# A change to a kernel

A Trainium2 kernel in Tile for eight cores. Each change is traced through the code before it is run; then its result is given, and at the end why.

## The inputs

From the reference program:

~~~python
kernel_name = 'mk_adaln_d1_jaxref_r8_c41acb'
~~~

The reference program's inputs, by name, type and shape, before any split over the cores:

~~~text
L0_attn_x: bfloat16 [16, 256, 128]
L0_attn_Wk: bfloat16 [128, 128]
L0_attn_Wq: bfloat16 [128, 128]
L0_attn_Wv: bfloat16 [128, 128]
L0_ffn_gate_w: bfloat16 [64, 128]
L0_ffn_gate_bias: bfloat16 [64]
L0_ffn_eg_w: bfloat16 [64, 64, 128]
L0_ffn_eu_w: bfloat16 [64, 64, 128]
L0_ffn_ed_w: bfloat16 [64, 128, 64]
L0_ffn_sg_w: bfloat16 [128, 128]
L0_ffn_su_w: bfloat16 [128, 128]
L0_ffn_sd_w: bfloat16 [128, 128]
L0_c: bfloat16 [16, 128]
L0_wmod: bfloat16 [128, 768]
~~~

## The kernel

This version passes the check below.

~~~python
import concourse.bass as bass
from concourse import mybir
BF = mybir.dt.bfloat16
F32 = mybir.dt.float32
I32 = mybir.dt.int32
ALU = mybir.AluOpType
ACT = mybir.ActivationFunctionType
AX = mybir.AxisListType
ET = mybir.EngineType
RG = [list(range(8))]
STATIC_PAIRS = 12
DIRECT_PAIRS = 2
def input_shard_spec():
    eight = ("core_a", "core_b", "hbm")
    return {
        "L0_attn_x": (eight, None, None),
        "L0_c": (eight, None),
        "L0_ffn_eg_w": (eight, None, None),
        "L0_ffn_eu_w": (eight, None, None),
        "L0_ffn_ed_w": (eight, None, None),
    }
def kernel(tc, ins, outs):
    nc = tc.nc
    with (
        nc.allow_low_precision("bf16 matmul operands"),
        nc.allow_non_contiguous_dma("small strided loads"),
        tc.tile_pool(name="const", bufs=1) as cp,
        tc.tile_pool(name="w", bufs=1) as wp,
        tc.tile_pool(name="act", bufs=1) as ap,
        tc.tile_pool(name="work", bufs=3) as kp,
        tc.tile_pool(name="ps", bufs=2, space=bass.MemoryType.PSUM) as ps,
        tc.manual_schedule(),
    ):
        body(tc, nc, ins, outs, cp, wp, ap, kp, ps)
def body(tc, nc, ins, outs, cp, wp, ap, kp, ps):
    every = wp.tile([128, 64, 2, 64], BF, name="every")
    everyd = wp.tile([64, 64, 128], BF, name="everyd")
    oall = [ap.tile([128, 8, 2, 128], BF, name=f"oall{b}") for b in range(2)]
    with tc.collective(replica_groups=RG, shared_outs=[every[:], everyd[:], oall[0][:], oall[1][:]], sems=4) as cc:
        program(tc, nc, ins, outs, cp, wp, ap, kp, ps, cc, every, everyd, oall)
def program(tc, nc, ins, outs, cp, wp, ap, kp, ps, cc, every, everyd, oall):
    out = outs[0]
    x = ins["L0_attn_x"]
    sm_scale = 128.0 ** -0.5
    V, S, P, T, G = nc.vector, nc.scalar, nc.sync, nc.tensor, nc.gpsimd
    def tp():
        return ps.tile([128, 4, 128], BF, tag="tp", name="tp")
    def mm(tag="mm", bufs=2):
        return ps.tile([128, 512], F32, tag=tag, name=tag, bufs=bufs)
    def warm(n, tag="mm2"):
        scratch = mm(tag)
        for _ in range(n):
            T.matmul(scratch[:], lhsT=ident[:], rhs=wmod[:, 0:512], start=True, stop=True)
    xb = ap.tile([128, 4, 128], BF, name="xb")
    wqk = cp.tile([128, 2, 128], BF, name="wqk")
    wv = cp.tile([128, 128], BF, name="wv")
    cT = cp.tile([128, 2], BF, name="cT")
    wmod = cp.tile([128, 768], BF, name="wmod")
    egn = wp.tile([128, 4, 128], BF, name="egn")
    eun = wp.tile([128, 4, 128], BF, name="eun")
    edn = wp.tile([128, 8, 64], BF, name="edn")
    edp = wp.tile([128, 8, 64], BF, name="edp")
    shn = cp.tile([128, 3, 128], BF, name="shn")
    gwn = cp.tile([64, 128], BF, name="gwn")
    gbias = cp.tile([128, 64], BF, name="gbias")
    edv = ins["L0_ffn_ed_w"][:, :, :].rearrange("e h i -> h e i")
    P.dma_start(out=xb[:, 0:2, :], in_=x[0].rearrange("(p h) d -> p h d", h=2))
    S.dma_start(out=cT[:], in_=ins["L0_c"][:, :].rearrange("b d -> d b"))
    P.dma_start(out=xb[:, 2:4, :], in_=x[1].rearrange("(p h) d -> p h d", h=2))
    S.dma_start(out=wmod[:], in_=ins["L0_wmod"][:, :])
    P.dma_start(out=wqk[:, 0, :], in_=ins["L0_attn_Wq"][:, :])
    P.dma_start(out=wqk[:, 1, :], in_=ins["L0_attn_Wk"][:, :])
    P.dma_start(out=egn[:], in_=ins["L0_ffn_eg_w"][:, :, :].flatten_outer_dims().rearrange("(p q) h -> p q h", q=4))
    P.dma_start(out=eun[:], in_=ins["L0_ffn_eu_w"][:, :, :].flatten_outer_dims().rearrange("(p q) h -> p q h", q=4))
    P.dma_start(out=edn[:], in_=edv)
    P.dma_start(out=gwn[:], in_=ins["L0_ffn_gate_w"][:, :])
    P.dma_start(out=wv[:], in_=ins["L0_attn_Wv"][:, :])
    P.dma_start(out=gbias[:], in_=ins["L0_ffn_gate_bias"][:].unsqueeze(0).to_broadcast([128, 64]))
    P.dma_start(out=shn[:, 0, :], in_=ins["L0_ffn_sg_w"][:, :])
    P.dma_start(out=shn[:, 1, :], in_=ins["L0_ffn_su_w"][:, :])
    P.dma_start(out=shn[:, 2, :], in_=ins["L0_ffn_sd_w"][:, :])
    S.preload_act_table_set("natural_log_exp_and_others")
    ident = cp.tile([128, 128], BF, name="ident")
    identf = cp.tile([128, 128], F32, name="identf")
    cent = cp.tile([128, 128], F32, name="cent")
    mask = cp.tile([128, 128], BF, name="mask")
    eps = cp.tile([128, 1], F32, name="eps")
    tri = cp.tile([64, 64], BF, name="tri")
    onesb = cp.tile([128, 1], BF, name="onesb")
    evec = cp.tile([64, 1], BF, name="evec")
    iotas = cp.tile([64, 64], F32, name="iotas")
    PT = ap.tile([128, 2, 2, 256], BF, name="PT")
    Va = ap.tile([128, 4, 130], BF, name="Va")
    eall = wp.tile([64, 64, 64], BF, name="eall")
    eallf = eall[:].rearrange("e s i -> e (s i)")
    G.memset(eps[:], 1e-5)
    G.memset(ident[:], 0.0)
    G.affine_select(out=ident[:], in_=ident[:], compare_op=ALU.not_equal, fill=1.0, base=0, pattern=[[-1, 128]], channel_multiplier=1)
    G.memset(mask[:], 0.0)
    G.affine_select(out=mask[:], in_=mask[:], compare_op=ALU.is_ge, fill=-1e30, base=0, pattern=[[-1, 128]], channel_multiplier=1)
    G.memset(PT[:, :, 1, 0:128], 0.0)
    G.memset(Va[:, :, 128:130], 1.0)
    G.memset(cent[:], -1.0 / 128.0)
    G.affine_select(out=cent[:], in_=cent[:], compare_op=ALU.not_equal, fill=127.0 / 128.0, base=0, pattern=[[-1, 128]], channel_multiplier=1)
    G.tensor_copy(identf[:], ident[:])
    G.memset(onesb[:], 1.0)
    G.memset(tri[:], 0.0)
    G.affine_select(out=tri[:], in_=tri[:], compare_op=ALU.is_ge, fill=1.0, base=0, pattern=[[-1, 64]], channel_multiplier=1)
    G.affine_select(out=tri[:], in_=tri[:], compare_op=ALU.not_equal, fill=-64.0, base=0, pattern=[[-1, 64]], channel_multiplier=1)
    G.iota(iotas[:], pattern=[[1, 64]], base=-64, channel_multiplier=0, allow_small_or_imprecise_dtypes=True)
    G.iota(evec[:], pattern=[[0, 1]], base=0, channel_multiplier=1, allow_small_or_imprecise_dtypes=True)
    for q in range(2):
        G.tensor_copy(eall[:, 24 * q:24 + 40 * q, :], ident[0:64, 24 * q:24 + 40 * q].unsqueeze(2).to_broadcast([64, 24 + 16 * q, 64]))
        if q == 0:
            G.tensor_copy(edp[:].rearrange("h e (q p) -> h e q p", q=4), edn[:].rearrange("h e (p q) -> h e q p", q=4))
    def rstd(mv, b, rs):
        s = slice(2 * b, 2 * b + 2)
        S.activation(out=rs[:, s], in_=mv[:, s, 1], func=ACT.Ln, bias=eps[:])
        S.activation(out=rs[:, s], in_=rs[:, s], func=ACT.Exp, scale=-0.5)
    st1 = ap.tile([128, 4, 6], F32, name="st1")
    mv1 = ap.tile([128, 4, 2], F32, name="mv1")
    rs1 = ap.tile([128, 4], F32, name="rs1")
    nm1 = ap.tile([128, 4], F32, name="nm1")
    xn = ap.tile([128, 4, 128], BF, name="xn")
    th = cp.tile([128, 2], F32, name="th")
    sc2 = cp.tile([128, 2], F32, name="sc2")
    sres = cp.tile([128, 2], F32, name="sres")
    scT = cp.tile([128, 3, 2], BF, name="scT")
    wqkT = cp.tile([128, 2, 128], BF, name="wqkT")
    amat = cp.tile([128, 128], BF, name="amat")
    hT = ap.tile([128, 512], BF, name="hT")
    def normalize(j):
        V.tensor_scalar(out=xn[:, j, :], in0=xb[:, j, :], scalar1=mv1[:, j, 0:1], scalar2=rs1[:, j:j + 1], op0=ALU.subtract, op1=ALU.mult)
    S.activation(out=th[:], in_=cT[:], func=ACT.Exp, scale=-1.0)
    V.bn_stats(out=st1[:, 0, :], in_=xb[:, 0, :])
    V.bn_stats(out=st1[:, 1, :], in_=xb[:, 1, :])
    V.bn_aggr(out=mv1[:, 0, :], in_=st1[:, 0, :])
    V.bn_aggr(out=mv1[:, 1, :], in_=st1[:, 1, :])
    rstd(mv1, 0, rs1)
    V.bn_stats(out=st1[:, 2, :], in_=xb[:, 2, :])
    V.tensor_scalar(out=th[:], in0=th[:], scalar1=1.0, scalar2=None, op0=ALU.add)
    V.bn_stats(out=st1[:, 3, :], in_=xb[:, 3, :])
    V.reciprocal(sc2[:], th[:])
    V.bn_aggr(out=mv1[:, 2, :], in_=st1[:, 2, :])
    V.bn_aggr(out=mv1[:, 3, :], in_=st1[:, 3, :])
    V.tensor_tensor(out=sres[:], in0=sc2[:], in1=cT[:], op=ALU.mult)
    rstd(mv1, 1, rs1)
    normalize(0)
    V.tensor_copy(scT[:, 0, :], sres[:])
    normalize(1)
    V.tensor_tensor(out=sres[:], in0=sres[:], in1=scT[:, 0, :], op=ALU.subtract)
    V.scalar_tensor_tensor(out=nm1[:, 3:4], in0=mv1[:, 3:4, 0], scalar=-1.0, in1=rs1[:, 3:4], op0=ALU.mult, op1=ALU.mult)
    V.tensor_copy(scT[:, 1, :], sres[:])
    normalize(2)
    V.tensor_tensor(out=sres[:], in0=sres[:], in1=scT[:, 1, :], op=ALU.subtract)
    pwt = tp()
    T.transpose(pwt[:, 0, :], wqk[:, 0, :], ident[:])
    T.transpose(pwt[:, 1, :], wqk[:, 1, :], ident[:])
    S.copy(wqkT[:], pwt[:, 0:2, :])
    S.activation(out=xn[:, 3, :], in_=xb[:, 3, :], func=ACT.Identity, scale=rs1[:, 3:4], bias=nm1[:, 3:4])
    px = ps.tile([128, 4, 128], BF, tag="pf", name="px")
    px1 = ps.tile([128, 4, 128], BF, tag="pf", name="px1")
    for j in range(2):
        T.transpose(px[:, j, :], xn[:, j, :], ident[:])
    pm = mm()
    for k, j in enumerate((0, 1, 3, 4)):
        for q in range(2):
            T.matmul(pm[:, 2 * k:2 * k + 2], lhsT=wmod[:, 128 * j:128 * j + 128], rhs=scT[:, q, :], start=q == 0, stop=q == 1)
    modT = cp.tile([128, 4, 2], F32, name="modT")
    pmv = pm[:, 0:8].rearrange("d (j b) -> d j b", j=4)
    V.tensor_copy(modT[:, 0::2, :], pmv[:, 0::2, :])
    V.tensor_scalar(out=modT[:, 1::2, :], in0=pmv[:, 1::2, :], scalar1=1.0, scalar2=None, op0=ALU.add)
    V.tensor_copy(scT[:, 2, :], sres[:])
    pa = mm()
    T.matmul(pa[:, 0:128], lhsT=wqkT[:, 0, :], rhs=wqkT[:, 1, :], start=True, stop=True)
    S.activation(out=amat[:], in_=pa[:, 0:128], func=ACT.Copy, scale=sm_scale)
    for j in range(2):
        T.transpose(px1[:, j, :], xn[:, 2 + j, :], ident[:])
    V.tensor_scalar(out=hT[:, 0:256].rearrange("d (p h) -> d h p", h=2), in0=px[:, 0:2, :],
                    scalar1=modT[:, 1, 0:1], scalar2=modT[:, 0, 0:1], op0=ALU.mult, op1=ALU.add)
    S.activation(out=hT[:, 256:512].rearrange("d (p h) -> d h p", h=2), in_=px1[:, 0:2, :], func=ACT.Identity,
                 scale=modT[:, 1, 1:2], bias=modT[:, 0, 1:2])
    gates = cp.tile([128, 2, 256], F32, name="gates")
    gsg = cp.tile([128, 2, 256], F32, name="gsg")
    gabs = cp.tile([128, 2, 256], F32, name="gabs")
    def gate_rows(g):
        pg = mm()
        w = wmod[:, 128 * (2 + 3 * g):128 * (3 + 3 * g)]
        for b in range(2):
            for q in range(3):
                T.matmul(pg[:, 128 * b:128 * b + 128], lhsT=scT[:, q, b:b + 1].to_broadcast([128, 128]), rhs=w, start=q == 0, stop=q == 2)
        V.tensor_scalar(out=gsg[:, g, :], in0=pg[:, 0:256], scalar1=0.0, scalar2=0.5, op0=ALU.is_ge, op1=ALU.subtract)
        S.activation(out=gabs[:, g, :], in_=pg[:, 0:256], func=ACT.Abs, scale=2.0)
    def gate_clamp(g, eng):
        if eng is V:
            V.scalar_tensor_tensor(out=gates[:, g, :], in0=gabs[:, g, :], scalar=0.5, in1=gsg[:, g, :], op0=ALU.max, op1=ALU.mult)
        else:
            G.tensor_scalar(out=gabs[:, g, :], in0=gabs[:, g, :], scalar1=0.5, scalar2=None, op0=ALU.max)
            G.tensor_tensor(out=gates[:, g, :], in0=gabs[:, g, :], in1=gsg[:, g, :], op=ALU.mult)
    mine = wp.tile([128, 8, 2, 64], BF, name="mine")
    mined = wp.tile([64, 8, 128], BF, name="mined")
    pw = {}
    def up_turn(w):
        pw[w] = pt = tp()
        src = (egn, eun)[w]
        for q in range(4):
            T.transpose(pt[:, q, :], src[:, q, :], ident[:])
    def up_copy(w, eng):
        o = mine[:, :, w, :].rearrange("h e (q p) -> h q e p", q=4)
        i = pw[w][:, :, :].rearrange("h q (e p) -> h q e p", e=8)
        (V.tensor_copy if eng is V else S.copy)(o, i)
    def down_turn():
        pw["d"] = pt = tp()
        for k in range(4):
            T.transpose(pt[:, k, :], edp[:, 2 * k:2 * k + 2, :].rearrange("h e i -> h (e i)"), ident[:])
    def down_copy(g):
        V.tensor_copy(mined[:, g::2, :], pw["d"][64 * g:64 * g + 64, :, :])
    def gather_weights():
        cc.remote_dma_broadcast_einops(every[:].rearrange("p (r e) w i -> p r (e w i)", r=8), mine[:].rearrange("p e w i -> p (e w i)"), remote_sem=cc.sems[0], repeat="R p f -> S p R f")
        cc.remote_dma_broadcast_einops(everyd[:].rearrange("p (r e) h -> p r (e h)", r=8), mined[:].rearrange("p e h -> p (e h)"), remote_sem=cc.sems[1], repeat="R p f -> S p R f")
    GT = ap.tile([128, 512], BF, name="GT")
    mx = ap.tile([128, 4], F32, name="mx")
    Pm = ap.tile([128, 2, 384], BF, name="Pm")
    x1 = ap.tile([128, 4, 128], F32, name="x1")
    rsm = ap.tile([128, 4], F32, name="rsm")
    pS = {}
    pV = {}
    pO = {}
    def proj(b):
        t0 = 256 * b
        pG = mm("mm2", 2)
        T.matmul(pG[:, 0:256], lhsT=amat[:], rhs=hT[:, t0:t0 + 256], start=True, stop=True)
        S.copy(GT[:, t0:t0 + 256], pG[:, 0:256])
    def value(b):
        t0 = 256 * b
        pV[b] = p = mm()
        for k in range(2):
            T.matmul(p[:, 128 * k:128 * k + 128], lhsT=hT[:, t0 + 128 * k:t0 + 128 * k + 128], rhs=wv[:], start=True, stop=True)
    def value_copy(b):
        V.tensor_tensor(out=Va[:, 2 * b:2 * b + 2, 0:128], in0=pV[b][:, 0:256].rearrange("t (h d) -> t h d", h=2),
                        in1=gates[:, 0, 128 * b:128 * b + 128].unsqueeze(1).to_broadcast([128, 2, 128]), op=ALU.mult)
    def score(b):
        t0 = 256 * b
        tag = ("pf", "mm2")[b]
        s = pS[b, 0] = mm(tag, 2)
        T.matmul(s[:, 0:128], lhsT=ident[:], rhs=mask[:], start=True, stop=False)
        T.matmul(s[:, 0:128], lhsT=GT[:, t0:t0 + 128], rhs=hT[:, t0:t0 + 128], start=False, stop=True)
        s = pS[b, 1] = mm(tag, 2)
        T.matmul(s[:, 0:256], lhsT=GT[:, t0 + 128:t0 + 256], rhs=hT[:, t0:t0 + 256], start=True, stop=False)
        T.matmul(s[:, 128:256], lhsT=ident[:], rhs=mask[:], start=False, stop=True)
    def rowmax(b, i):
        j = 2 * b + i
        V.tensor_reduce(out=mx[:, j:j + 1], in_=pS[b, i][:, 0:128 + 128 * i], axis=AX.X, op=ALU.max, negate=True)
        S.activation(out=Pm[:, b, 128 * i:128 + 256 * i], in_=pS[b, i][:, 0:128 + 128 * i], func=ACT.Exp, bias=mx[:, j:j + 1])
    def turn(b):
        pt = tp()
        for k in range(3):
            T.transpose(pt[:, k, :], Pm[:, b, 128 * k:128 * k + 128], ident[:])
        S.copy(PT[:, b, 0, :], pt[:, 0:2, :].rearrange("m k n -> m (k n)"))
        S.copy(PT[:, b, 1, 128:256], pt[:, 2, :])
    def attend(b):
        for h in range(2):
            po = pO[b, h] = mm("pf", 2)
            for k in range(2):
                T.matmul(po[:, 0:129], lhsT=PT[:, b, k, h::2], rhs=Va[:, 2 * b + k, 0:129], start=k == 0, stop=k == 1)
    def residual(b):
        for h in range(2):
            V.reciprocal(rsm[:, 2 * b + h:2 * b + h + 1], pO[b, h][:, 128:129])
        for h in range(2):
            j = 2 * b + h
            V.scalar_tensor_tensor(out=x1[:, j, :], in0=pO[b, h][:, 0:128], scalar=rsm[:, j:j + 1], in1=xb[:, j, :], op0=ALU.mult, op1=ALU.add)
    biasb = cp.tile([128, 64], F32, name="biasb")
    gwT = cp.tile([128, 64], F32, name="gwT")
    gwb = cp.tile([128, 2, 64], F32, name="gwb")
    gwc = cp.tile([128, 2, 64], F32, name="gwc")
    lc = cp.tile([128, 2, 64], F32, name="lc")
    shT = cp.tile([128, 3, 128], BF, name="shT")
    def router_turn():
        pt = tp()
        T.transpose(pt[:, 0, 0:64], gwn[:], ident[0:64, 0:64])
        S.copy(gwT[:], pt[:, 0, 0:64])
        for b in range(2):
            G.tensor_scalar(out=gwb[:, b, :], in0=gwT[:], scalar1=modT[:, 3, b:b + 1], scalar2=None, op0=ALU.mult)
    def router_weights():
        pc = mm()
        T.matmul(pc[:, 0:128], lhsT=cent[:], rhs=gwb[:].rearrange("d b e -> d (b e)"), start=True, stop=True)
        for b in range(2):
            T.matmul(pc[:, 128 + 64 * b:192 + 64 * b], lhsT=modT[:, 2, b:b + 1].to_broadcast([128, 128]), rhs=gwT[:], start=True, stop=True)
        S.copy(gwc[:].rearrange("d b e -> d (b e)"), pc[:, 0:128])
        S.copy(lc[:].rearrange("d b e -> d (b e)"), pc[:, 128:256])
    st2 = ap.tile([128, 4, 6], F32, name="st2")
    mv2 = ap.tile([128, 4, 2], F32, name="mv2")
    rs2 = ap.tile([128, 4], F32, name="rs2")
    xn2 = ap.tile([128, 4, 128], BF, name="xn2")
    x1T = ap.tile([128, 512], F32, name="x1T")
    h2 = ap.tile([128, 512], BF, name="h2")
    lg = ap.tile([128, 4, 64], F32, name="lg")
    sg = ap.tile([128, 4, 64], F32, name="sg")
    pX = {}
    pL = {}
    def stats2(b):
        for j in (2 * b, 2 * b + 1):
            V.bn_stats(out=st2[:, j, :], in_=x1[:, j, :])
        for j in (2 * b, 2 * b + 1):
            V.bn_aggr(out=mv2[:, j, :], in_=st2[:, j, :])
        rstd(mv2, b, rs2)
    def x1_turn(b):
        pX[b] = p = mm()
        for j in range(2):
            T.transpose(p[:, 128 * j:128 * j + 128], x1[:, 2 * b + j, :], identf[:])
        S.copy(x1T[:, 256 * b:256 * b + 256], p[:, 0:256])
    def logits(b):
        pL[b] = p = mm("mm2", 2)
        for j in range(2):
            t = 2 * b + j
            T.matmul(p[:, 64 * j:64 * j + 64], lhsT=x1T[:, 128 * t:128 * t + 128], rhs=gwc[:, b, :], start=True, stop=True)
    def scale_logits(b):
        for j in (2 * b, 2 * b + 1):
            V.scalar_tensor_tensor(out=lg[:, j, :], in0=pL[b][:, 64 * (j % 2):64 * (j % 2) + 64], scalar=rs2[:, j:j + 1], in1=lc[:, b, :],
                                   op0=ALU.mult, op1=ALU.add)
        q = slice(2 * b, 2 * b + 2)
        S.activation(out=sg[:, q, :], in_=lg[:, q, :], func=ACT.Exp, scale=-1.0)
        S.activation(out=sg[:, q, :], in_=sg[:, q, :], func=ACT.Ln, bias=1.0)
        S.activation(out=sg[:, q, :], in_=sg[:, q, :], func=ACT.Exp, scale=-1.0)
    def norm2(b):
        for j in (2 * b, 2 * b + 1):
            G.tensor_scalar(out=xn2[:, j, :], in0=x1[:, j, :], scalar1=mv2[:, j, 0:1], scalar2=rs2[:, j:j + 1], op0=ALU.subtract, op1=ALU.mult)
    def norm2_turn(b):
        pt = tp()
        for j in range(2):
            T.transpose(pt[:, j, :], xn2[:, 2 * b + j, :], ident[:])
        S.activation(out=h2[:, 256 * b:256 * b + 256], in_=pt[:, 0:2, :].rearrange("d j t -> d (j t)"), func=ACT.Identity,
                     scale=modT[:, 3, b:b + 1], bias=modT[:, 2, b:b + 1])
    score2 = ap.tile([128, 4, 64], F32, name="score2")
    gmx = ap.tile([128, 4, 8], F32, name="gmx")
    gs = ap.tile([128, 4, 8], F32, name="gs")
    gm = ap.tile([128, 4, 8], F32, name="gm")
    ms = ap.tile([128, 4, 64], F32, name="ms")
    top = ap.tile([128, 4, 8], F32, name="top")
    ws = ap.tile([128, 4], F32, name="ws")
    rw = ap.tile([128, 4], F32, name="rw")
    sel = ap.tile([128, 4, 64], F32, name="sel")
    comb = ap.tile([128, 4, 64], BF, name="comb")
    def route(b):
        q = slice(2 * b, 2 * b + 2)
        js = (2 * b, 2 * b + 1)
        yield V.tensor_tensor(out=score2[:, q, :], in0=sg[:, q, :], in1=biasb[:].unsqueeze(1).to_broadcast([128, 2, 64]), op=ALU.add)
        yield V.tensor_reduce(out=gmx[:, q, :].rearrange("t j g -> t (j g)"), in_=score2[:, q, :].rearrange("t j (g e) -> t (j g) e", g=8),
                              axis=AX.X, op=ALU.max)
        for j in js:
            V.max(out=gs[:, j, :], in_=gmx[:, j, :])
        yield
        yield V.tensor_tensor(out=gm[:, q, :], in0=gmx[:, q, :], in1=gs[:, q, 3:4].to_broadcast([128, 2, 8]), op=ALU.is_ge)
        yield V.tensor_tensor(out=ms[:, q, :].rearrange("t j (g e) -> t (j g) e", g=8),
                              in0=score2[:, q, :].rearrange("t j (g e) -> t (j g) e", g=8),
                              in1=gm[:, q, :].rearrange("t j g -> t (j g)").unsqueeze(2).to_broadcast([128, 16, 8]), op=ALU.mult)
        for j in js:
            V.max(out=top[:, j, :], in_=ms[:, j, :])
        yield
        for j in js:
            V.scalar_tensor_tensor(out=sel[:, j, :], in0=ms[:, j, :], scalar=top[:, j, 5:6], in1=ms[:, j, :], op0=ALU.is_ge, op1=ALU.mult,
                                   accum_out=ws[:, j:j + 1])
        yield
        yield V.tensor_scalar(out=ws[:, q], in0=ws[:, q], scalar1=1e-8, scalar2=None, op0=ALU.add)
        yield V.reciprocal(rw[:, q], ws[:, q])
        yield V.tensor_tensor(out=comb[:, q, :], in0=sel[:, q, :], in1=rw[:, q].unsqueeze(2).to_broadcast([128, 2, 64]), op=ALU.mult)
    gate_rows(0)
    gate_clamp(0, V)
    proj(0)
    proj(1)
    up_turn(0)
    up_copy(0, V)
    score(0)
    rowmax(0, 0)
    rowmax(0, 1)
    up_turn(1)
    up_copy(1, V)
    score(1)
    value(0)
    value(1)
    value_copy(0)
    down_turn()
    turn(0)
    down_copy(0)
    rowmax(1, 0)
    rowmax(1, 1)
    down_copy(1)
    gather_weights()
    router_turn()
    attend(0)
    turn(1)
    value_copy(1)
    residual(0)
    router_weights()
    x1_turn(0)
    attend(1)
    stats2(0)
    residual(1)
    norm2(0)
    logits(0)
    warm(4, "pf")
    x1_turn(1)
    stats2(1)
    norm2(1)
    scale_logits(0)
    logits(1)
    warm(4, "pf")
    norm2_turn(0)
    V.tensor_copy(biasb[:], gbias[:])
    scale_logits(1)
    norm2_turn(1)
    gate_rows(1)
    warm(10, "pf")
    r0, r1 = route(0), route(1)
    next(r0)
    next(r0)
    gens = [r0, r1]
    while gens:
        for g in list(gens):
            if g is r1 and next(g, "end") == "end":
                gens.remove(g)
            elif g is r0 and next(g, "end") == "end":
                gens.remove(g)
    S.preload_act_table_set("silu_and_others")
    psh = tp()
    for k in range(3):
        T.transpose(psh[:, k, :], shn[:, k, :], ident[:])
    S.copy(shT[:], psh[:, 0:3, :])
    hsh = ap.tile([128, 512], BF, name="hsh")
    ush = ap.tile([128, 512], BF, name="ush")
    ssh = ap.tile([128, 512], BF, name="ssh")
    pF = [mm("pf", 2), mm("pf", 2)]
    def shared():
        pg = ps.tile([128, 512], F32, tag="tp", name="pg")
        T.matmul(pg[:], lhsT=shT[:, 0, :], rhs=h2[:], start=True, stop=True)
        pu = mm("mm2", 2)
        T.matmul(pu[:], lhsT=shT[:, 1, :], rhs=h2[:], start=True, stop=True)
        S.activation(out=ssh[:], in_=pg[:], func=ACT.Silu)
        S.copy(ush[:], pu[:])
        G.tensor_tensor(out=hsh[:], in0=ssh[:], in1=ush[:], op=ALU.mult)
    def shared_down():
        for j in range(4):
            T.matmul(pF[j // 2][:, 128 * (j % 2):128 * (j % 2) + 128], lhsT=hsh[:, 128 * j:128 * j + 128], rhs=shT[:, 2, :],
                     start=j % 2 == 0, stop=False, skip_group_check=True)
    shared()
    warm(2, "mm")
    pk = mm()
    flags = sel[:].bitcast(BF).rearrange("t j (e w) -> t j e w", w=2)
    for j in range(4):
        T.matmul(pk[0:64, 0:1], lhsT=flags[:, j, :, 1], rhs=onesb[:], start=j == 0, stop=j == 3)
    actb = ap.tile([64, 1], BF, name="actb")
    V.tensor_scalar(out=actb[:], in0=pk[0:64, 0:1], scalar1=0.0, scalar2=None, op0=ALU.is_gt)
    warm(2, "mm2")
    pq = mm()
    T.matmul(pq[0:64, 0:1], lhsT=tri[:], rhs=actb[:], start=True, stop=True)
    T.matmul(pq[0:1, 65:66], lhsT=actb[:], rhs=onesb[0:64, :], start=True, stop=True)
    slot = ap.tile([64, 64], BF, name="slot")
    V.tensor_scalar(out=slot[:], in0=iotas[:], scalar1=pq[0:64, 0:1], scalar2=None, op0=ALU.is_equal)
    warm(2, "mm2")
    pi = mm()
    T.matmul(pi[0:1, 0:64], lhsT=evec[:], rhs=slot[:], start=True, stop=True)
    idx = ap.tile([1, 64], I32, name="idx")
    cnt = ap.tile([1, 1], I32, name="cnt")
    V.tensor_copy(idx[:], pi[0:1, 0:64])
    V.tensor_copy(cnt[:], pq[0:1, 65:66])
    warm(2, "mm2")
    pt = tp()
    for j in range(4):
        T.transpose(pt[0:64, j, :], comb[:, j, :], ident[:])
    combT = ap.tile([64, 512], BF, name="combT")
    V.tensor_copy(combT[:], pt[0:64, :, :].rearrange("e j t -> e (j t)"))
    combC = ap.tile([64, 512], BF, name="combC")
    def compact():
        pc = mm()
        T.matmul(pc[0:64, :], lhsT=slot[:], rhs=combT[:], start=True, stop=True)
        S.copy(combC[:], pc[0:64, :])
    why = "slot numbers come from a product with iota 0..63"
    def copy_weights(gw, dw, vals, eng=None):
        for k in range(2):
            e = vals[k]
            G.tensor_copy(gw[:, :, 64 * k:64 * k + 64], every[:, bass.ds(e, 1), :, :].rearrange("h o w i -> h (o w) i"))
            (G.tensor_copy if k == 0 or eng is None else S.copy)(dw[64 * k:64 * k + 64, :], everyd[:, bass.ds(e, 1), :].rearrange("p o h -> p (o h)"))
    def front(gw, selw, cb=None):
        pg = ps.tile([128, 512], F32, tag="tp", name="pg")
        T.matmul(pg[:], lhsT=gw[:, 0, :], rhs=h2[:], start=True, stop=True)
        pu = mm("mm2", 2)
        T.matmul(pu[:], lhsT=gw[:, 1, :], rhs=h2[:], start=True, stop=True)
        if cb is None:
            pb = mm()
            T.matmul(pb[:], lhsT=selw, rhs=combC[:], start=True, stop=True)
        s = kp.tile([128, 512], BF, tag="s", name="s")
        S.activation(out=s[:], in_=pg[:], func=ACT.Silu)
        if cb is None:
            cbt = kp.tile([128, 512], BF, tag="cb", name="cb")
            S.copy(cbt[:], pb[:])
            cb = cbt[:]
        hp = kp.tile([128, 512], BF, tag="hp", name="hp")
        V.tensor_tensor(out=hp[:], in0=s[:], in1=pu[:], op=ALU.mult)
        hq = kp.tile([128, 512], BF, tag="hq", name="hq")
        V.tensor_tensor(out=hq[:], in0=hp[:], in1=cb, op=ALU.mult)
        return hq
    def back(hq, dw, last):
        for j in range(4):
            T.matmul(pF[j // 2][:, 128 * (j % 2):128 * (j % 2) + 128], lhsT=hq[:, 128 * j:128 * j + 128], rhs=dw[:],
                     start=False, stop=last, skip_group_check=True)
    cc.wait_inc(cc.sems[0], 16, acquire=[every[:]])
    cc.wait_inc(cc.sems[1], 16, acquire=[everyd[:]])
    _, ev = nc.values_load_multi_w_load_instructions(idx[0:1, 0:2 * STATIC_PAIRS], engines=[ET.Pool], min_val=0, max_val=63,
                                                     skip_runtime_bounds_check_because=why)
    shared_down()
    compact()
    warm(4, "mm2")
    cbx = ap.tile([128, STATIC_PAIRS, 512], BF, name="cbx")
    for p in range(DIRECT_PAIRS, STATIC_PAIRS):
        for k in range(2):
            P.dma_start(out=cbx[64 * k:64 * k + 64, p, :], in_=combC[2 * p + k:2 * p + k + 1, :].unsqueeze(1).to_broadcast([1, 64, 512]))
    pend = []
    for p in range(STATIC_PAIRS):
        gw = kp.tile([128, 2, 128], BF, tag="gw", name="gw", bufs=STATIC_PAIRS)
        dw = kp.tile([128, 128], BF, tag="dw", name="dw", bufs=STATIC_PAIRS)
        copy_weights(gw, dw, ev[2 * p:2 * p + 2])
        hq = front(gw, eallf[:, 128 * p:128 * p + 128], cbx[:, p, :] if p >= DIRECT_PAIRS else None)
        pend.append((hq, dw))
        if p >= 2:
            back(*pend[p - 2], False)
    gate_clamp(1, G)
    back(*pend[-2], False)
    back(*pend[-1], False)
    n = nc.values_load(cnt[0:1, 0:1], min_val=0, max_val=64, skip_runtime_bounds_check_because="a count of 64 flags")
    with tc.If(n > 2 * STATIC_PAIRS):
        with tc.For_i(2 * STATIC_PAIRS, n, 2) as i:
            _, ev2 = nc.values_load_multi_w_load_instructions(idx[0:1, bass.ds(i, 2)], engines=[ET.Pool], min_val=0, max_val=63,
                                                              skip_runtime_bounds_check_because=why)
            gw = kp.tile([128, 2, 128], BF, tag="gw", name="gw", bufs=STATIC_PAIRS)
            dw = kp.tile([128, 128], BF, tag="dw", name="dw", bufs=STATIC_PAIRS)
            copy_weights(gw, dw, ev2)
            hq = front(gw, eallf[:, bass.ds(64 * i, 128)])
            back(hq, dw, False)
    ob = [ap.tile([128, 2, 128], BF, name=f"ob{b}") for b in range(2)]
    ov = out[:, :, :].rearrange("(r b) (p h) d -> b p r (h d)", r=8, h=2)
    for b in range(2):
        t = kp.tile([128, 256], F32, tag="ot", name="ot")
        V.tensor_tensor(out=t[:], in0=pF[b][:, 0:256], in1=gates[:, 1, :].rearrange("p (b d) -> p b d", b=2)[:, b:b + 1, :].to_broadcast([128, 2, 128]), op=ALU.mult)
        V.tensor_tensor(out=ob[b][:], in0=t[:].rearrange("p (h d) -> p h d", h=2), in1=x1[:, 2 * b:2 * b + 2, :], op=ALU.add)
        cc.remote_dma_broadcast_einops(oall[b][:].rearrange("p r h d -> p r (h d)"), ob[b][:].rearrange("p h d -> p (h d)"),
                                       remote_sem=cc.sems[2 + b], repeat="R p f -> S p R f")
    for b in range(2):
        cc.wait_inc(cc.sems[2 + b], 16, acquire=[oall[b][:]])
        (P, S)[b].dma_start(out=ov[b], in_=oall[b][:].rearrange("p r h d -> p r (h d)"))
~~~

## The check

Each version is built for the chip and then run in the instruction-level simulator with its race detector on. The run must end, and the outputs must be finite and agree with the reference within bounds. A version can fail by a data race, a semaphore race, a deadlock, NaN or inf, wrong values, a read of memory that it has not written, or a refusal by the build. The simulator fills memory that was never written with NaN and refuses most reads of bytes that still belong to an earlier tile. Tile gives a tile its slot at its first write; tiles of one tag take their slots in the order in which the code first writes them, while other ready work may be reordered; a deadlock over slots is found when the kernel is built. The race detector takes semaphore waits and drains, with what follows from them, as order. Queue order serves between TensorE's matmuls and transposes, except in the row-tile case below; on another engine it does not order a compute instruction's write after an earlier compute instruction's read, whatever the distance. It also counts as data races, when nothing orders them, two engines on one PSUM bank and 32-partition quadrant, reads included; two matmuls from different row tiles of one tiling mode into one bank and quadrant; and two Pool instructions in which different Q7 cores both read or both write the same 16 partitions, the cores being counted from each operand's start partition. A wait on an engine's compute instruction covers its earlier compute instructions. Most reads of SBUF or PSUM bytes last written under another tensor's name are refused, padding included.

## Change 1, to the kernel above

~~~diff
--- before.py
+++ after.py
@@ -9,7 +9,7 @@
 ET = mybir.EngineType
 RG = [list(range(8))]
 STATIC_PAIRS = 12
-DIRECT_PAIRS = 2
+DIRECT_PAIRS = 4
 def input_shard_spec():
     eight = ("core_a", "core_b", "hbm")
     return {
@@ -91,8 +91,6 @@
     iotas = cp.tile([64, 64], F32, name="iotas")
     PT = ap.tile([128, 2, 2, 256], BF, name="PT")
     Va = ap.tile([128, 4, 130], BF, name="Va")
-    eall = wp.tile([64, 64, 64], BF, name="eall")
-    eallf = eall[:].rearrange("e s i -> e (s i)")
     G.memset(eps[:], 1e-5)
     G.memset(ident[:], 0.0)
     G.affine_select(out=ident[:], in_=ident[:], compare_op=ALU.not_equal, fill=1.0, base=0, pattern=[[-1, 128]], channel_multiplier=1)
@@ -109,10 +107,7 @@
     G.affine_select(out=tri[:], in_=tri[:], compare_op=ALU.not_equal, fill=-64.0, base=0, pattern=[[-1, 64]], channel_multiplier=1)
     G.iota(iotas[:], pattern=[[1, 64]], base=-64, channel_multiplier=0, allow_small_or_imprecise_dtypes=True)
     G.iota(evec[:], pattern=[[0, 1]], base=0, channel_multiplier=1, allow_small_or_imprecise_dtypes=True)
-    for q in range(2):
-        G.tensor_copy(eall[:, 24 * q:24 + 40 * q, :], ident[0:64, 24 * q:24 + 40 * q].unsqueeze(2).to_broadcast([64, 24 + 16 * q, 64]))
-        if q == 0:
-            G.tensor_copy(edp[:].rearrange("h e (q p) -> h e q p", q=4), edn[:].rearrange("h e (p q) -> h e q p", q=4))
+    G.tensor_copy(edp[:].rearrange("h e (q p) -> h e q p", q=4), edn[:].rearrange("h e (p q) -> h e q p", q=4))
     def rstd(mv, b, rs):
         s = slice(2 * b, 2 * b + 2)
         S.activation(out=rs[:, s], in_=mv[:, s, 1], func=ACT.Ln, bias=eps[:])
@@ -189,12 +184,13 @@
         for b in range(2):
             for q in range(3):
                 T.matmul(pg[:, 128 * b:128 * b + 128], lhsT=scT[:, q, b:b + 1].to_broadcast([128, 128]), rhs=w, start=q == 0, stop=q == 2)
-        V.tensor_scalar(out=gsg[:, g, :], in0=pg[:, 0:256], scalar1=0.0, scalar2=0.5, op0=ALU.is_ge, op1=ALU.subtract)
         S.activation(out=gabs[:, g, :], in_=pg[:, 0:256], func=ACT.Abs, scale=2.0)
-    def gate_clamp(g, eng):
-        if eng is V:
+        if g == 0:
+            V.tensor_scalar(out=gsg[:, g, :], in0=pg[:, 0:256], scalar1=0.0, scalar2=0.5, op0=ALU.is_ge, op1=ALU.subtract)
             V.scalar_tensor_tensor(out=gates[:, g, :], in0=gabs[:, g, :], scalar=0.5, in1=gsg[:, g, :], op0=ALU.max, op1=ALU.mult)
         else:
+            S.copy(gsg[:, g, :], pg[:, 0:256])
+            G.tensor_scalar(out=gsg[:, g, :], in0=gsg[:, g, :], scalar1=0.0, scalar2=0.5, op0=ALU.is_ge, op1=ALU.subtract)
             G.tensor_scalar(out=gabs[:, g, :], in0=gabs[:, g, :], scalar1=0.5, scalar2=None, op0=ALU.max)
             G.tensor_tensor(out=gates[:, g, :], in0=gabs[:, g, :], in1=gsg[:, g, :], op=ALU.mult)
     mine = wp.tile([128, 8, 2, 64], BF, name="mine")
@@ -365,7 +361,6 @@
         yield V.reciprocal(rw[:, q], ws[:, q])
         yield V.tensor_tensor(out=comb[:, q, :], in0=sel[:, q, :], in1=rw[:, q].unsqueeze(2).to_broadcast([128, 2, 64]), op=ALU.mult)
     gate_rows(0)
-    gate_clamp(0, V)
     proj(0)
     proj(1)
     up_turn(0)
@@ -398,29 +393,25 @@
     residual(1)
     norm2(0)
     logits(0)
-    warm(4, "pf")
     x1_turn(1)
     stats2(1)
     norm2(1)
     scale_logits(0)
     logits(1)
-    warm(4, "pf")
-    norm2_turn(0)
     V.tensor_copy(biasb[:], gbias[:])
     scale_logits(1)
+    norm2_turn(0)
     norm2_turn(1)
     gate_rows(1)
-    warm(10, "pf")
+    warm(8, "pf")
     r0, r1 = route(0), route(1)
-    next(r0)
-    next(r0)
-    gens = [r0, r1]
-    while gens:
-        for g in list(gens):
-            if g is r1 and next(g, "end") == "end":
-                gens.remove(g)
-            elif g is r0 and next(g, "end") == "end":
-                gens.remove(g)
+    for _ in range(2):
+        next(r0)
+    for _ in range(7):
+        next(r1)
+        next(r0, None)
+    for _ in r0:
+        pass
     S.preload_act_table_set("silu_and_others")
     psh = tp()
     for k in range(3):
@@ -443,89 +434,98 @@
             T.matmul(pF[j // 2][:, 128 * (j % 2):128 * (j % 2) + 128], lhsT=hsh[:, 128 * j:128 * j + 128], rhs=shT[:, 2, :],
                      start=j % 2 == 0, stop=False, skip_group_check=True)
     shared()
-    warm(2, "mm")
+    flags = sel[:].bitcast(BF).rearrange("t j (e w) -> t j e w", w=2)
+    actb = ap.tile([64, 1], BF, name="actb")
+    slot = ap.tile([64, 64], BF, name="slot")
+    idx = ap.tile([1, 64], I32, name="idx")
+    cnt = ap.tile([1, 1], I32, name="cnt")
+    combT = ap.tile([64, 512], BF, name="combT")
+    combC = ap.tile([64, 512], BF, name="combC")
+    sw = ap.tile([64, DIRECT_PAIRS, 128], BF, name="sw")
     pk = mm()
-    flags = sel[:].bitcast(BF).rearrange("t j (e w) -> t j e w", w=2)
     for j in range(4):
         T.matmul(pk[0:64, 0:1], lhsT=flags[:, j, :, 1], rhs=onesb[:], start=j == 0, stop=j == 3)
-    actb = ap.tile([64, 1], BF, name="actb")
     V.tensor_scalar(out=actb[:], in0=pk[0:64, 0:1], scalar1=0.0, scalar2=None, op0=ALU.is_gt)
-    warm(2, "mm2")
+    next(r1)
+    warm(1)
     pq = mm()
     T.matmul(pq[0:64, 0:1], lhsT=tri[:], rhs=actb[:], start=True, stop=True)
     T.matmul(pq[0:1, 65:66], lhsT=actb[:], rhs=onesb[0:64, :], start=True, stop=True)
-    slot = ap.tile([64, 64], BF, name="slot")
+    warm(1)
+    next(r1)
     V.tensor_scalar(out=slot[:], in0=iotas[:], scalar1=pq[0:64, 0:1], scalar2=None, op0=ALU.is_equal)
-    warm(2, "mm2")
+    next(r1)
     pi = mm()
     T.matmul(pi[0:1, 0:64], lhsT=evec[:], rhs=slot[:], start=True, stop=True)
-    idx = ap.tile([1, 64], I32, name="idx")
-    cnt = ap.tile([1, 1], I32, name="cnt")
     V.tensor_copy(idx[:], pi[0:1, 0:64])
-    V.tensor_copy(cnt[:], pq[0:1, 65:66])
-    warm(2, "mm2")
     pt = tp()
     for j in range(4):
         T.transpose(pt[0:64, j, :], comb[:, j, :], ident[:])
-    combT = ap.tile([64, 512], BF, name="combT")
     V.tensor_copy(combT[:], pt[0:64, :, :].rearrange("e j t -> e (j t)"))
-    combC = ap.tile([64, 512], BF, name="combC")
+    for p in range(DIRECT_PAIRS):
+        V.tensor_copy(sw[:, p, :].rearrange("e (k i) -> e k i", k=2), slot[:, 2 * p:2 * p + 2].unsqueeze(2).to_broadcast([64, 2, 64]))
+    V.tensor_copy(cnt[:], pq[0:1, 65:66])
     def compact():
-        pc = mm()
+        pc = mm("mm2")
         T.matmul(pc[0:64, :], lhsT=slot[:], rhs=combT[:], start=True, stop=True)
         S.copy(combC[:], pc[0:64, :])
     why = "slot numbers come from a product with iota 0..63"
-    def copy_weights(gw, dw, vals, eng=None):
+    def copy_weights(gw, dw, vals, spread=True):
         for k in range(2):
-            e = vals[k]
-            G.tensor_copy(gw[:, :, 64 * k:64 * k + 64], every[:, bass.ds(e, 1), :, :].rearrange("h o w i -> h (o w) i"))
-            (G.tensor_copy if k == 0 or eng is None else S.copy)(dw[64 * k:64 * k + 64, :], everyd[:, bass.ds(e, 1), :].rearrange("p o h -> p (o h)"))
-    def front(gw, selw, cb=None):
+            G.tensor_copy(gw[:, :, 64 * k:64 * k + 64], every[:, bass.ds(vals[k], 1), :, :].rearrange("h o w i -> h (o w) i"))
+        for k in range(2):
+            (S.copy if spread and k else G.tensor_copy)(dw[64 * k:64 * k + 64, :], everyd[:, bass.ds(vals[k], 1), :].rearrange("p o h -> p (o h)"))
+    def front(gw, selw, cb=None, evac=False):
         pg = ps.tile([128, 512], F32, tag="tp", name="pg")
         T.matmul(pg[:], lhsT=gw[:, 0, :], rhs=h2[:], start=True, stop=True)
         pu = mm("mm2", 2)
         T.matmul(pu[:], lhsT=gw[:, 1, :], rhs=h2[:], start=True, stop=True)
         if cb is None:
             pb = mm()
-            T.matmul(pb[:], lhsT=selw, rhs=combC[:], start=True, stop=True)
+            T.matmul(pb[:], lhsT=selw, rhs=combT[:], start=True, stop=True)
         s = kp.tile([128, 512], BF, tag="s", name="s")
         S.activation(out=s[:], in_=pg[:], func=ACT.Silu)
+        u = pu
+        if evac:
+            u = kp.tile([128, 512], BF, tag="u", name="u")
+            S.copy(u[:], pu[:])
         if cb is None:
             cbt = kp.tile([128, 512], BF, tag="cb", name="cb")
             S.copy(cbt[:], pb[:])
             cb = cbt[:]
         hp = kp.tile([128, 512], BF, tag="hp", name="hp")
-        V.tensor_tensor(out=hp[:], in0=s[:], in1=pu[:], op=ALU.mult)
+        V.tensor_tensor(out=hp[:], in0=s[:], in1=u[:], op=ALU.mult)
+        return hp, cb
+    def weigh(hp, cb):
         hq = kp.tile([128, 512], BF, tag="hq", name="hq")
         V.tensor_tensor(out=hq[:], in0=hp[:], in1=cb, op=ALU.mult)
         return hq
-    def back(hq, dw, last):
+    def back(hq, dw):
         for j in range(4):
             T.matmul(pF[j // 2][:, 128 * (j % 2):128 * (j % 2) + 128], lhsT=hq[:, 128 * j:128 * j + 128], rhs=dw[:],
-                     start=False, stop=last, skip_group_check=True)
+                     start=False, stop=False, skip_group_check=True)
     cc.wait_inc(cc.sems[0], 16, acquire=[every[:]])
     cc.wait_inc(cc.sems[1], 16, acquire=[everyd[:]])
-    _, ev = nc.values_load_multi_w_load_instructions(idx[0:1, 0:2 * STATIC_PAIRS], engines=[ET.Pool], min_val=0, max_val=63,
+    _, ev = nc.values_load_multi_w_load_instructions(idx[0:1, 0:2 * STATIC_PAIRS], engines=[ET.Pool, ET.Activation], min_val=0, max_val=63,
                                                      skip_runtime_bounds_check_because=why)
     shared_down()
     compact()
-    warm(4, "mm2")
     cbx = ap.tile([128, STATIC_PAIRS, 512], BF, name="cbx")
     for p in range(DIRECT_PAIRS, STATIC_PAIRS):
         for k in range(2):
             P.dma_start(out=cbx[64 * k:64 * k + 64, p, :], in_=combC[2 * p + k:2 * p + k + 1, :].unsqueeze(1).to_broadcast([1, 64, 512]))
-    pend = []
-    for p in range(STATIC_PAIRS):
-        gw = kp.tile([128, 2, 128], BF, tag="gw", name="gw", bufs=STATIC_PAIRS)
-        dw = kp.tile([128, 128], BF, tag="dw", name="dw", bufs=STATIC_PAIRS)
-        copy_weights(gw, dw, ev[2 * p:2 * p + 2])
-        hq = front(gw, eallf[:, 128 * p:128 * p + 128], cbx[:, p, :] if p >= DIRECT_PAIRS else None)
-        pend.append((hq, dw))
+    fr, hq, dws = {}, {}, {}
+    for p in range(STATIC_PAIRS + 2):
+        if p < STATIC_PAIRS:
+            gw = kp.tile([128, 2, 128], BF, tag="gw", name="gw", bufs=STATIC_PAIRS)
+            dws[p] = kp.tile([128, 128], BF, tag="dw", name="dw", bufs=STATIC_PAIRS)
+            copy_weights(gw, dws[p], ev[2 * p:2 * p + 2])
+            direct = p < DIRECT_PAIRS
+            fr[p] = front(gw, sw[:, p, :] if direct else None, None if direct else cbx[:, p, :], not direct and p % 3 == 0)
+        if 1 <= p <= STATIC_PAIRS:
+            hq[p - 1] = weigh(*fr[p - 1])
         if p >= 2:
-            back(*pend[p - 2], False)
-    gate_clamp(1, G)
-    back(*pend[-2], False)
-    back(*pend[-1], False)
+            back(hq[p - 2], dws[p - 2])
     n = nc.values_load(cnt[0:1, 0:1], min_val=0, max_val=64, skip_runtime_bounds_check_because="a count of 64 flags")
     with tc.If(n > 2 * STATIC_PAIRS):
         with tc.For_i(2 * STATIC_PAIRS, n, 2) as i:
@@ -533,9 +533,10 @@
                                                               skip_runtime_bounds_check_because=why)
             gw = kp.tile([128, 2, 128], BF, tag="gw", name="gw", bufs=STATIC_PAIRS)
             dw = kp.tile([128, 128], BF, tag="dw", name="dw", bufs=STATIC_PAIRS)
-            copy_weights(gw, dw, ev2)
-            hq = front(gw, eallf[:, bass.ds(64 * i, 128)])
-            back(hq, dw, False)
+            copy_weights(gw, dw, ev2, False)
+            sx = kp.tile([64, 128], BF, tag="sx", name="sx")
+            V.tensor_copy(sx[:].rearrange("e (k i) -> e k i", k=2), slot[:, bass.ds(i, 2)].unsqueeze(2).to_broadcast([64, 2, 64]))
+            back(weigh(*front(gw, sx[:])), dw)
     ob = [ap.tile([128, 2, 128], BF, name=f"ob{b}") for b in range(2)]
     ov = out[:, :, :].rearrange("(r b) (p h) d -> b p r (h d)", r=8, h=2)
     for b in range(2):
~~~

### Trace

1. The diff in order.
- `DIRECT_PAIRS` 2 to 4.
- `eall`/`eallf` and their two Pool copies go. The `edp` copy stays, once.
- `gate_rows`: Abs comes first. g=0 clamps on V; g=1 copies `pg` to `gsg` on S and clamps on G. `gate_clamp` goes.
- Two `warm(4, "pf")` go, `warm(10)` becomes 8, and `norm2_turn(0)` moves later.
- The route generators are advanced by counted `next` calls.
- Tiles are declared earlier; `sw` [64,4,128] is new. The last three steps of `r1` interleave with `pk`, `pq`, `pi` (tag mm).
- `compact` moves from tag mm to mm2.
- `copy_weights` puts the second `dw` half on S, and index values load on Pool and Activation.
- `front` multiplies by `combT`, may evacuate `pu` to `u`, and splits off `weigh`. The loop is pipelined.
- The dynamic loop builds `sx` from `slot`.

2. Is any removed name still used? Both `gate_clamp` calls are deleted, and the dynamic loop's `eallf` becomes `sx[:]`. `combC` still feeds `cbx`. `edp` reads `edn`, loaded by `P.dma_start(out=edn[:], in_=edv)`, before `down_turn`. Space: `eall` frees 8192 B; `sw` takes 1024, `u` 3x1024 and `sx` 3x256, so usage falls.

3. Gates, g=0. S reads `pg`, then V reads the same bank. The language's bank tracking serializes different engines on one bank, and V's clamp reads `gabs` through a tracked dependence. The values are unchanged.

4. Gates, g=1. `S.copy(gsg[:, g, :], pg[:, 0:256])` keeps the sign, in F32. G turns it into 1-0.5 or 0-0.5, clamps `gabs` at 0.5 and multiplies, all on SBUF. All operands start at partition 0 with 128 partitions, so each Q7 core meets only its own 16 partitions. `gates[:, 1, :]` is first read by the final V multiply, much later.

5. Do the generators finish? `route` has yields after score2, gmx, gs, gm, ms, top, sel, ws, rw, comb: ten. `r0` advances 2, then 7 times, reaching 9 (rw); `for _ in r0` performs comb. `r1` advances 7 and ends after sel, so both halves of `sel` exist when `flags[:, j, :, 1]` feeds `pk`. Is `comb[:, 2:4]` written before its transposes? Three more `next(r1)` calls perform ws, rw and comb, the third before `pi`; the transposes follow. Yield ten exists, so there is no StopIteration.

6. Slots of tag mm (2). `pk` takes one, `pq` the other. `pi` needs `pk` released, whose reader `actb` is issued earlier. `pq` is read by `slot` and finally by `V.tensor_copy(cnt[:], pq[0:1, 65:66])`, after `pi` but before the next mm tile, `pb` of pair 0. Would `compact` have needed one? It is on mm2, whose users are shared's `pu`, two warm scratches, `pc`, then the fronts' `pu`; each predecessor's reader is issued first. No cycle arises. On tp, the order is `psh`, `pg`, `pt`, then front `pg`, again with earlier readers.

7. Shortened warm-ups: on pf, attention outputs are read by `residual` before the warm(8) scratch and both `pF` tiles take slots. Nothing reads the scratches. `norm2_turn(0)` still follows `norm2(0)` and precedes `h2` use.

8. Selection operand. `sw[:, p, :]` is `slot` columns 2p and 2p+1, each repeated 64 times: [64,128]. With `combT` [64,512] the contraction is 64, start partitions are 0, and output is [128,512] in one bank. Row 64k+i gets the weight of the expert in slot 2p+k. Formerly `eallf` picked that row from `combC`, so the values match. For p=0 columns 0,1; p=3 columns 6,7. Pairs 4..11 use `cbx`, filled by DMA for exactly that range. Empty slots give zero columns, hence zero weight. All four `sw` slices are written before first read.

9. Do the indices on Activation work? `engines=[ET.Pool, ET.Activation]` matches users G and S. `idx` is written by V before the load. The S copy reads `everyd[:, ds, :]` on partitions 0..63 and writes `dw[64:128, :]`: one SBUF input, one SBUF output, dynamic step only in the free dimension. G writes rows 0..63, disjoint. Is S ordered after the remote broadcast? `cc.wait_inc(cc.sems[1], 16, acquire=[everyd[:]])` acquires the tile, so tracked readers on any engine follow; the output path likewise acquires `oall` and reads it from S. The register budget on Activation is not printed; the load is 24 values, the same number that Pool carries.

10. Pipeline run. p=0: front(0). p=1: front(1), weigh(0). p=2: front(2), weigh(1), back(0). p=6: front with `u`, since 6%3==0; S copies `pu` before V multiplies two SBUF tiles, both starting in quadrant 0. p=11: front(11), weigh(10), back(9). p=12: weigh(11), back(10). p=13: back(11). Every pair is weighed and accumulated once.

11. Can three kp buffers run out? `hp` and `cb` of p are last read by weigh in trip p+1; `hq` is read one trip after its write. At most two are live. `pu(p)` needs `pu(p-2)`, whose V or S reader was issued in trip p-2. `gw` and `dw` have 12 buffers for 12 pairs; the dynamic loop reuses them only after their `back`.

12. Accumulation in `pF`: `shared_down` precedes every `back`; its j=0 and j=2 start the banks, and later column groups find cleared bits. By the Trainium skill's PSUM page that overwrites first and then adds. `stop` stays False, as `last` always was, so that flag is unaltered.

13. Dynamic loop. i starts at 24, step 2, at most 62, so `slot[:, bass.ds(i, 2)]` ends at column 63. `sx` is written by V before T reads it, `copy_weights(..., False)` stays on Pool where `ev2` exists, and `slot` survives. On Pool, `everyd` is read from start partition 0 in both copies, so cores keep to their own partitions there.

14. No step gives a failure. The riskiest new access is the Activation read of `everyd` through register indices, closed by the acquire on `cc.sems[1]` and the two-engine load of `idx`. The version is expected to pass, with the residual doubt on Activation's registers.

Verdict before the run: it passes the check (chance of passing: 83 in 100).

### Result

The version passed the check.

## Why change 1 passed

A near version read memory that it had not written, or went out of bounds:

~~~text
concourse.bass_interp.WorkerFailure: Worker process crashed during simulation: 1 (exit code 1), 2 (exit code 1), 3 (exit code 1), 4 (exit code 1), 5 (exit code 1), 6 (exit code 1), 7 (exit code 1), 8 (exit code 1)
Worker 1 raised RuntimeError: Attempt to read data for sbuf tensor sel_281 (id: 78) accessed memory that's uninitialized
(The other workers' errors are in this exception's `raised`, and on stderr.)
~~~

From that version to this one:

~~~diff
--- before.py
+++ after.py
@@ -408,5 +408,5 @@
     for _ in range(2):
         next(r0)
-    for _ in range(6):
+    for _ in range(7):
         next(r1)
         next(r0, None)
~~~

The easiest place to break is the hand-counted interleaving of the two `route` generators, which decides whether `sel` is complete before `pk` reads it. `route` yields ten times: score2, gmx, gs, gm, ms, top, sel, ws, rw, comb. `for _ in range(7):` calls `next(r1)` seven times, and the seventh call issues the two `V.scalar_tensor_tensor(out=sel[:, j, :]` instructions for `j` 2 and 3. The matmuls with `lhsT=flags[:, j, :, 1]`, whose `flags` is a view of `sel`, then read four written slices. The three later `next(r1)` calls issue ws, rw and comb before the transposes of `comb[:, j, :]`.

The near version differs only in `range(6)`. There `r1` stops after `top`, so `sel[:, 2:4]` is unwritten when `flags` is read at `j` 2 and 3. Its message, `sbuf tensor sel_281 ... accessed memory that's uninitialized`, names that tensor; the matmul into `pk` is the likely reader, since the message prints no instruction. Dependence tracking cannot help, because the write would be traced only after the read. That a read of unwritten bytes fails comes from the check's rule; the counts come from the code.

On a chip. No chip run of this version is shown, and a pass in the simulator leaves that open.

The trace in hindsight. Step 5 decided it: it counted the ten yields, placed `r1` "after sel", and put the third later call before `pi`. The recount agrees: `r1` stands at 7, then reaches 8, 9 and 10; `r0` reaches 2 + 7 = 9 and its last loop gives comb. Step 14 named the Activation read as the riskiest access, while the near run shows the seventh `next(r1)` is an equally thin margin. The pass settles the open doubt of step 9, that the two-engine index load builds with Activation's registers. Whether the dynamic loop's arm was taken is not shown by the result.

To carry over. When a change replaces a run-to-exhaustion interleaving of generators with counted `next` calls, number every yield and check that each writing step has been issued before the first line that reads the bytes it writes.
